# Per-column value scales at the start of the quantised cross-attention block: the vector engine's share of the turn, reduce and spread exchange

A Trainium2 kernel in raw Bass, reviewed for correctness before it was run.

## The reference

~~~python
import numpy as np
import jax
import jax.numpy as jnp
def _softmax(x, axis=-1):
    return jax.nn.softmax(x, axis=axis)
def _gelu(x):
    return jax.nn.gelu(x, approximate=True)
def _silu(x):
    return jax.nn.silu(x)
def _sigmoid(x):
    return jax.nn.sigmoid(x)
def _layernorm(x, axis=-1, eps=1e-05):
    m = jnp.mean(x, axis=axis, keepdims=True)
    v = jnp.var(x, axis=axis, keepdims=True)
    return (x - m) / jnp.sqrt(v + eps)
def _scatter_add(tgt, idx, src, axis=0):
    return tgt.at[idx].add(src)
def _segment_sum(src, seg, n):
    return jax.ops.segment_sum(src, seg, n)
kernel_name = 'mk_perceiver_d1_seqx_r2_7e8c6c'
def setup_inputs(seed: int=0):
    np.random.seed(seed)
    _w = jnp.asarray
    def _rec_inputs():
        import jax
        import jax.numpy as jnp
        _rk = jax.random.key(seed)
        x = 7.22e-05 + 1 * jax.random.normal(jax.random.fold_in(_rk, 1), (4, 128, 1024), jnp.float32)
        _lenS = 128 - jax.random.randint(jax.random.fold_in(_rk, 7), (4,), 0, max(1, 128 // 4) + 1, jnp.int32)
        _lenS2 = 2048 - jax.random.randint(jax.random.fold_in(_rk, 8), (4,), 0, max(1, 2048 // 4) + 1, jnp.int32)
        _ctx_2048P = jax.random.normal(jax.random.fold_in(_rk, 11), (4, 16, 1024), jnp.float32)
        _ctx_2048c = jax.random.dirichlet(jax.random.fold_in(_rk, 511), 0.3 * jnp.ones((16,), jnp.float32), (4, 2048))
        _ctx_2048t = jnp.einsum('bsk,bkd->bsd', _ctx_2048c, _ctx_2048P)
        _ctx_2048t = _ctx_2048t * jax.lax.rsqrt(jnp.mean(jnp.square(_ctx_2048t)) + 1e-12) * 0.953939
        ctx_2048 = -0.000514642 + 1.00011 * (_ctx_2048t + 0.3 * jax.random.normal(jax.random.fold_in(_rk, 611), (4, 2048, 1024), jnp.float32))
        return (x, ctx_2048)
    x, ctx_2048 = _rec_inputs()
    def _L0_xattn_setup():
        import jax, jax.numpy as jnp
        import numpy as np
        D_MODEL = 1024
        NUM_HEADS = 16
        HEAD_DIM = D_MODEL // NUM_HEADS
        def _fq_sym(x, axis):
            s = jnp.max(jnp.abs(x), axis=axis, keepdims=True) / 127.0
            s = jnp.maximum(s, 1e-08)
            q = jnp.clip(jnp.round(x / s), -127.0, 127.0) * s
            return x + jax.lax.stop_gradient(q - x)
        def _fq_unsigned(x, axis):
            s = jnp.max(x, axis=axis, keepdims=True) / 255.0
            s = jnp.maximum(s, 1e-08)
            q = jnp.clip(jnp.round(x / s), 0.0, 255.0) * s
            return x + jax.lax.stop_gradient(q - x)
        key = jax.random.key(seed)
        ks = jax.random.split(key, 8)
        B, N, M, C = (2, 1024, 256, D_MODEL)
        return {'x': jax.random.normal(ks[0], (B, N, C), jnp.float32), 'cond': jax.random.normal(ks[1], (B, M, C), jnp.float32), 'Wq': jax.random.normal(ks[2], (C, C), jnp.float32) * 0.02, 'bq': jnp.zeros((C,), jnp.float32), 'Wkv': jax.random.normal(ks[3], (C, 2 * C), jnp.float32) * 0.02, 'bkv': jnp.zeros((2 * C,), jnp.float32), 'Wp': jax.random.normal(ks[4], (C, C), jnp.float32) * 0.02, 'bp': jnp.zeros((C,), jnp.float32)}
    _L0_xattn_all = _L0_xattn_setup()
    _L0_xattn_in = {k: v for k, v in _L0_xattn_all.items() if k in ('Wq', 'bq', 'Wkv', 'bkv', 'Wp', 'bp')}
    del _L0_xattn_all
    def _L0_attn_setup():
        import jax, jax.numpy as jnp
        import numpy as np
        N_HEADS = 16
        def _rope_tables(seq_len, head_dim, dtype=jnp.float32):
            pos = jnp.arange(seq_len, dtype=jnp.float32)[:, None]
            exps = -jnp.arange(0, head_dim, 2, dtype=jnp.float32) / head_dim
            thetas = jnp.repeat(jnp.power(10000.0, exps), 2)
            angles = pos * thetas[None, :]
            return (jnp.cos(angles).astype(dtype), jnp.sin(angles).astype(dtype))
        def _apply_rope(x, cos, sin):
            x_even = x[..., 0::2]
            x_odd = x[..., 1::2]
            x_rot = jnp.stack((-x_odd, x_even), axis=-1).reshape(x.shape)
            return x * cos[None, :, None, :] + x_rot * sin[None, :, None, :]
        key = jax.random.key(seed)
        ks = jax.random.split(key, 5)
        B, S, E = (2, 1024, 1024)
        scale = 1.0 / np.sqrt(E)
        return {'x': jax.random.normal(ks[0], (B, S, E), dtype=jnp.float32), 'Wq': jax.random.normal(ks[1], (E, E), dtype=jnp.float32) * scale, 'bq': jnp.zeros((E,), dtype=jnp.float32), 'Wk': jax.random.normal(ks[2], (E, E), dtype=jnp.float32) * scale, 'bk': jnp.zeros((E,), dtype=jnp.float32), 'Wv': jax.random.normal(ks[3], (E, E), dtype=jnp.float32) * scale, 'bv': jnp.zeros((E,), dtype=jnp.float32), 'Wo': jax.random.normal(ks[4], (E, E), dtype=jnp.float32) * scale, 'bo': jnp.zeros((E,), dtype=jnp.float32)}
    _L0_attn_all = _L0_attn_setup()
    _L0_attn_in = {k: v for k, v in _L0_attn_all.items() if k in ('Wq', 'bq', 'Wk', 'bk', 'Wv', 'bv', 'Wo', 'bo')}
    del _L0_attn_all
    def _L0_ffn_setup():
        import jax, jax.numpy as jnp
        import numpy as np
        _FP4_LUT = jnp.array([0.0, 0.5, 1.0, 1.5, 2.0, 3.0, 4.0, 6.0, -0.0, -0.5, -1.0, -1.5, -2.0, -3.0, -4.0, -6.0], dtype=jnp.float32)
        GROUP_SIZE = 128
        EPS = 1e-06
        def _dequant_fp4(packed_i32, scales_f16, group_size):
            out_f, in_p = packed_i32.shape
            w = packed_i32.astype(jnp.uint32)
            shifts = jnp.arange(8, dtype=jnp.uint32) * 4
            nib = w[:, :, None] >> shifts & jnp.uint32(15)
            vals = _FP4_LUT[nib.astype(jnp.int32)].reshape(out_f, in_p * 8)
            s = scales_f16.astype(jnp.float32).T
            s_full = jnp.repeat(s, group_size, axis=1)
            return vals * s_full
        key = jax.random.key(seed)
        k1, k2, k3, k4, k5 = jax.random.split(key, 5)
        B, S, H, I = (4, 1024, 1024, 2816)
        x = jax.random.normal(k1, (B, S, H), dtype=jnp.float32)
        gate_up_packed = jax.random.randint(k2, (2 * I, H // 8), 0, 2147483647, dtype=jnp.int32)
        gate_up_scales = jax.random.uniform(k3, (H // GROUP_SIZE, 2 * I), dtype=jnp.float32).astype(jnp.float16)
        down_packed = jax.random.randint(k4, (H, I // 8), 0, 2147483647, dtype=jnp.int32)
        down_scales = jax.random.uniform(k5, (I // GROUP_SIZE, H), dtype=jnp.float32).astype(jnp.float16)
        return {'x': x, 'gate_up_packed': gate_up_packed, 'gate_up_scales': gate_up_scales, 'down_packed': down_packed, 'down_scales': down_scales}
    _L0_ffn_all = _L0_ffn_setup()
    _L0_ffn_in = {k: v for k, v in _L0_ffn_all.items() if k in ('gate_up_packed', 'gate_up_scales', 'down_packed', 'down_scales')}
    del _L0_ffn_all
    return {'x': x, 'ctx_2048': ctx_2048, 'L0_xattn_Wq': _L0_xattn_in['Wq'], 'L0_xattn_bq': _L0_xattn_in['bq'], 'L0_xattn_Wkv': _L0_xattn_in['Wkv'], 'L0_xattn_bkv': _L0_xattn_in['bkv'], 'L0_xattn_Wp': _L0_xattn_in['Wp'], 'L0_xattn_bp': _L0_xattn_in['bp'], 'L0_attn_Wq': _L0_attn_in['Wq'], 'L0_attn_bq': _L0_attn_in['bq'], 'L0_attn_Wk': _L0_attn_in['Wk'], 'L0_attn_bk': _L0_attn_in['bk'], 'L0_attn_Wv': _L0_attn_in['Wv'], 'L0_attn_bv': _L0_attn_in['bv'], 'L0_attn_Wo': _L0_attn_in['Wo'], 'L0_attn_bo': _L0_attn_in['bo'], 'L0_ffn_gate_up_packed': _L0_ffn_in['gate_up_packed'], 'L0_ffn_gate_up_scales': _L0_ffn_in['gate_up_scales'], 'L0_ffn_down_packed': _L0_ffn_in['down_packed'], 'L0_ffn_down_scales': _L0_ffn_in['down_scales']}
def reference(x, ctx_2048, L0_xattn_Wq, L0_xattn_bq, L0_xattn_Wkv, L0_xattn_bkv, L0_xattn_Wp, L0_xattn_bp, L0_attn_Wq, L0_attn_bq, L0_attn_Wk, L0_attn_bk, L0_attn_Wv, L0_attn_bv, L0_attn_Wo, L0_attn_bo, L0_ffn_gate_up_packed, L0_ffn_gate_up_scales, L0_ffn_down_packed, L0_ffn_down_scales):
    import jax
    import jax.numpy as jnp
    def _L0_xattn_ref(x, cond, Wq, bq, Wkv, bkv, Wp, bp):
        import jax, jax.numpy as jnp
        import numpy as np
        D_MODEL = 1024
        NUM_HEADS = 16
        HEAD_DIM = D_MODEL // NUM_HEADS
        def _fq_sym(x, axis):
            s = jnp.max(jnp.abs(x), axis=axis, keepdims=True) / 127.0
            s = jnp.maximum(s, 1e-08)
            q = jnp.clip(jnp.round(x / s), -127.0, 127.0) * s
            return x + jax.lax.stop_gradient(q - x)
        def _fq_unsigned(x, axis):
            s = jnp.max(x, axis=axis, keepdims=True) / 255.0
            s = jnp.maximum(s, 1e-08)
            q = jnp.clip(jnp.round(x / s), 0.0, 255.0) * s
            return x + jax.lax.stop_gradient(q - x)
        B, N, C = x.shape
        H, hd = (NUM_HEADS, HEAD_DIM)
        q = (x @ Wq + bq).reshape(1, B * N, H, hd)
        kv = (cond @ Wkv + bkv).reshape(1, -1, 2, H, hd)
        k, v = (kv[:, :, 0], kv[:, :, 1])
        scale = 1.0 / np.sqrt(hd).astype(np.float32)
        q = jnp.transpose(q * scale, (0, 2, 1, 3))
        k = jnp.transpose(k, (0, 2, 1, 3))
        v = jnp.transpose(v, (0, 2, 1, 3))
        q = _fq_sym(q, axis=-1)
        k = _fq_sym(k, axis=-1)
        v = _fq_sym(v, axis=2)
        attn = jnp.einsum('bhqd,bhkd->bhqk', q, k)
        attn = jax.nn.softmax(attn.astype(jnp.float32), axis=-1)
        attn = _fq_unsigned(attn, axis=-1)
        out = jnp.einsum('bhqk,bhkd->bhqd', attn, v)
        out = jnp.transpose(out, (0, 2, 1, 3)).reshape(B, N, C)
        return out @ Wp + bp
    def _L0_attn_ref(x, Wq, bq, Wk, bk, Wv, bv, Wo, bo):
        import jax, jax.numpy as jnp
        import numpy as np
        N_HEADS = 16
        def _rope_tables(seq_len, head_dim, dtype=jnp.float32):
            pos = jnp.arange(seq_len, dtype=jnp.float32)[:, None]
            exps = -jnp.arange(0, head_dim, 2, dtype=jnp.float32) / head_dim
            thetas = jnp.repeat(jnp.power(10000.0, exps), 2)
            angles = pos * thetas[None, :]
            return (jnp.cos(angles).astype(dtype), jnp.sin(angles).astype(dtype))
        def _apply_rope(x, cos, sin):
            x_even = x[..., 0::2]
            x_odd = x[..., 1::2]
            x_rot = jnp.stack((-x_odd, x_even), axis=-1).reshape(x.shape)
            return x * cos[None, :, None, :] + x_rot * sin[None, :, None, :]
        B, S, E = x.shape
        H = N_HEADS
        D = E // H
        cos, sin = _rope_tables(S, D, x.dtype)
        q = (x @ Wq + bq).reshape(B, S, H, D)
        k = (x @ Wk + bk).reshape(B, S, H, D)
        v = (x @ Wv + bv).reshape(B, S, H, D)
        q = _apply_rope(q, cos, sin)
        k = _apply_rope(k, cos, sin)
        scores = jnp.einsum('bshd,bthd->bhst', q, k) / jnp.sqrt(jnp.asarray(D, x.dtype))
        causal = jnp.triu(jnp.ones((S, S), dtype=bool), k=1)
        scores = jnp.where(causal[None, None], -jnp.inf, scores)
        attn = jax.nn.softmax(scores, axis=-1)
        out = jnp.einsum('bhst,bthd->bshd', attn, v).reshape(B, S, E)
        return out @ Wo + bo
    def _L0_ffn_ref(x, gate_up_packed, gate_up_scales, down_packed, down_scales):
        import jax, jax.numpy as jnp
        import numpy as np
        _FP4_LUT = jnp.array([0.0, 0.5, 1.0, 1.5, 2.0, 3.0, 4.0, 6.0, -0.0, -0.5, -1.0, -1.5, -2.0, -3.0, -4.0, -6.0], dtype=jnp.float32)
        GROUP_SIZE = 128
        EPS = 1e-06
        def _dequant_fp4(packed_i32, scales_f16, group_size):
            out_f, in_p = packed_i32.shape
            w = packed_i32.astype(jnp.uint32)
            shifts = jnp.arange(8, dtype=jnp.uint32) * 4
            nib = w[:, :, None] >> shifts & jnp.uint32(15)
            vals = _FP4_LUT[nib.astype(jnp.int32)].reshape(out_f, in_p * 8)
            s = scales_f16.astype(jnp.float32).T
            s_full = jnp.repeat(s, group_size, axis=1)
            return vals * s_full
        I = gate_up_packed.shape[0] // 2
        w_gu = _dequant_fp4(gate_up_packed, gate_up_scales, GROUP_SIZE)
        w_down = _dequant_fp4(down_packed, down_scales, GROUP_SIZE)
        gate_up = jnp.einsum('bsh,oh->bso', x, w_gu)
        gate, up = (gate_up[..., :I], gate_up[..., I:])
        h = jax.nn.silu(gate) * up
        y = jnp.einsum('bsi,hi->bsh', h, w_down)
        rms = jnp.sqrt(jnp.mean(y * y, axis=-1, keepdims=True) + EPS)
        return y / rms
    x = x + _L0_xattn_ref(_layernorm(x, axis=-1), ctx_2048, L0_xattn_Wq, L0_xattn_bq, L0_xattn_Wkv, L0_xattn_bkv, L0_xattn_Wp, L0_xattn_bp)
    x = x + _L0_attn_ref(_layernorm(x, axis=-1), L0_attn_Wq, L0_attn_bq, L0_attn_Wk, L0_attn_bk, L0_attn_Wv, L0_attn_bv, L0_attn_Wo, L0_attn_bo)
    x = x + _L0_ffn_ref(_layernorm(x, axis=-1), L0_ffn_gate_up_packed, L0_ffn_gate_up_scales, L0_ffn_down_packed, L0_ffn_down_scales)
    return x
_drawn_inputs = setup_inputs
def setup_inputs(seed=0):
    import zlib
    import numpy as np
    out = dict(_drawn_inputs(seed))
    spreads = {'L0_xattn_bq': (0.0, 0.8),
     'L0_xattn_bkv': (0.0, 0.1),
     'L0_xattn_bp': (0.0, 0.1),
     'L0_attn_bq': (0.0, 0.329),
     'L0_attn_bk': (0.0, 0.633),
     'L0_attn_bv': (0.0, 0.1),
     'L0_attn_bo': (0.0, 0.1)}
    factors = {}
    for name, (base, spread) in spreads.items():
        noise = np.random.default_rng([zlib.crc32(name.encode()), seed]).standard_normal(out[name].shape)
        drawn = base * np.exp(spread * noise) if base else spread * noise
        out[name] = jnp.asarray(drawn.astype(out[name].dtype))
    for name, factor in factors.items():
        out[name] = (out[name] * factor).astype(out[name].dtype)
    return out
~~~

## The kernel before

This version deadlocked:

~~~text
DeadlockException: Deadlock detected!
simulate(): machine quiescent with 45 timeline(s) still parked — deadlock:
  core 0 I-10242: parked on SemWait { wait: SyncWait { sync_type: semaphore, id: 151, ant_name: Some("at_filled"), wait_mode: sem_ge_imm, wait_value: Some(3), wait_reg: None }, receive_overhead_ns: 7 }
  core 0 I-10244: parked on DeviceAcquire { device: Engine { engine: DVE, component: WAIT_STAGE }, role: OTHER, parts: DeviceParts { mask: 65535, mode: 0 } }
  core 0 I-11324: parked on SemWait { wait: SyncWait { sync_type: semaphore, id: 146, ant_name: Some("vs_spread"), wait_mode: sem_ge_imm, wait_value: Some(1), wait_reg: None }, receive_overhead_ns: 8 }
  core 0 I-11326: parked on DeviceAcquire { device: Engine { engine: Activation, component: WAIT_STAGE }, role: OTHER, parts: DeviceParts { mask: 65535, mode: 0 } }
  core 0 I-11329: parked on DeviceAcquire { device: Engine { engine: Activation, component: WAIT_STAGE }, role: OTHER, parts: DeviceParts { mask: 65535, mode: 0 } }
  core 0 I-1855: parked on SemWait { wait: SyncWait { sync_type: semaphore, id: 155, ant_name: Some("at_exp"), wait_mode: sem_ge_imm, wait_value: Some(5), wait_reg: None }, receive_overhead_ns: 0 }
  core 0 I-2270: parked on SemWait { wait: SyncWait { sync_type: semaphore, id: 147, ant_name: Some("vs_ready"), wait_mode: sem_ge_imm, wait_value: Some(2), wait_reg: None }, receive_overhead_ns: 35 }
[cut]
~~~

Parts that the change does not touch are left out, as marked.

~~~python
from contextlib import ExitStack
import numpy as np
import concourse.bass as bass
from concourse import mybir
ALU = mybir.AluOpType
ACT = mybir.ActivationFunctionType
AX = mybir.AxisListType
F32 = mybir.dt.float32
F16 = mybir.dt.float16
U16 = mybir.dt.uint16
I32 = mybir.dt.int32
P = 128
B, S, D = 4, 128, 1024
T = B * S // P
HEADS, HD = 16, 64
KD = D // P
HALF = 512
NKV = 4 * 2048
KVT = NKV // P
X_SCALE, W_SCALE, K_SCALE = 16.0, 256.0, 64.0
UNSCALE = 1.0 / (X_SCALE * W_SCALE)
MAGIC = 1.5 * 2.0 ** 23
LEVELS = 127.0
LN_EPS, RMS_EPS = 1e-5, 1e-6
INNER = 2816
WORD = 8
NB = 3
GROUP_ROWS = 16
GROUPS = P // GROUP_ROWS
NCH_UP, NCH = NB * WORD // 2, NB * WORD // 2 + 2 * NB
NIBBLE = [4 * (m % 2) + m // 2 for m in range(WORD)]
SC_SCALE = 4096.0
NIB_SCALE = 2.0 ** -14
PROB_UNIT = 2.0 ** 24
H_SCALE = 2.0 ** -10
def flat_bcast(row, n):
    return row.rearrange("(a n) -> a n", a=1).to_broadcast((P, n))
class Chip:
# ... lines 39 to 45 left out
    def sem(self, name):
        return self.all.enter_context(self.nc.semaphore(name))
    def sb(self, ctx, name, shape, dt):
        return ctx.enter_context(self.nc.sbuf_tensor(name, shape, dt))
    def ps(self, ctx, name, shape, dt):
        return ctx.enter_context(self.nc.psum_tensor(name, shape, dt))
# ... lines 52 to 75 left out
def rsqrt_steps(nc, dve, done, n, root_ready, roots, var, root, tmp, rstd):
    dve.wait_ge(root_ready, roots)
    nc.vector.reciprocal(tmp, root).then_inc(done, 1)
    dve.wait_ge(done, n + 1)
    nc.vector.tensor_tensor(tmp, tmp, var, ALU.mult).then_inc(done, 1)
# ... lines 81 to 84 left out
    dve.wait_ge(done, n + 4)
    nc.vector.reciprocal(rstd, tmp).then_inc(done, 1)
    dve.wait_ge(done, n + 5)
def row_stats_of(chip, ctx):
# ... lines 89 to 92 left out
class Turner:
    STEPS = 3 * T + 5
# ... lines 95 to 262 left out
class Queries:
# ... lines 264 to 268 left out
    def vector(self, dve):
        nc = self.nc
        nc.vector.tensor_scalar(self.q[:], self.q[:], HD ** -0.5, None, ALU.mult).then_inc(self.scaled, 1)
        dve.wait_ge(self.scaled, 1)
        nc.vector.tensor_reduce(self.amax[:], self.q[:].rearrange("p t (h d) -> p t h d", d=HD), AX.X, ALU.max,
                                apply_absolute_value=True).then_inc(self.scaled, 1)
        dve.wait_ge(self.scaled, 2)
        nc.vector.tensor_scalar(self.scale[:], self.amax[:], 1.0 / LEVELS, 1e-8, ALU.mult, ALU.max)\
            .then_inc(self.scaled, 1)
        dve.wait_ge(self.scaled, 3)
        nc.vector.reciprocal(self.inv[:], self.scale[:]).then_inc(self.scaled, 1)
        nc.vector.tensor_scalar(self.exp_scale[:].rearrange("p h t -> p t h"), self.scale[:], 1.0 / K_SCALE, None,
                                ALU.mult).then_inc(self.scaled, 1)
# ... lines 282 to 298 left out
def keys_and_values(chip, ctx_d, rows, rows_loaded, w_hi, w_lo, bias, kt_d, v_d, vmax, ident16, queries, q_t, heads):
    nc = chip.nc
    NC = 2 * D // HALF
    vmax_cleared = chip.sem("kv_vmax_cleared")
    with ExitStack() as ctx:
# ... lines 304 to 323 left out
        LAST_PAIR = KVT // 2 - 1
        STEPS = 6
# ... lines 326 to 436 left out
        def _(dve):
# ... lines 438 to 446 left out
            def quantise(u, s):
                n = STEPS * u
                dve.wait_ge(taken, NC * u + 2)
                nc.vector.tensor_reduce(amax[:], heads_of(key[s][:]), AX.X, ALU.max,
                                        apply_absolute_value=True).then_inc(step, 1)
                dve.wait_ge(step, n + 1)
                nc.vector.tensor_scalar(scale[:], amax[:], 1.0 / LEVELS, 1e-8, ALU.mult, ALU.max).then_inc(step, 1)
                dve.wait_ge(step, n + 2)
                nc.vector.reciprocal(inv[:], scale[:]).then_inc(step, 1)
                nc.vector.tensor_scalar(scale64[:], scale[:], K_SCALE, None, ALU.mult).then_inc(step, 1)
                dve.wait_ge(step, n + 4)
# ... lines 458 to 476 left out
            def value_max(u, s, start):
                if not start:
                    dve.wait_ge(v_ready, u)
                dve.wait_ge(abs_ready, u + 1)
                nc.vector.tensor_tensor(vmax, vabs[:], vmax, ALU.max).then_inc(v_ready, 1)
            def body(i, first, last):
                for s in range(2):
# ... lines 484 to 528 left out
def attend_quantised(chip, q_t, exp_scale, heads, v_scale, col, twice, o, ident32, ident16, x_d, x, stores):
    nc = chip.nc
    SLOTS = 2 * T
    SC = 1024
    CH = NKV // SC
    GB = SC // P
    EC = NKV // 2
    PAIRS = HEADS // 2
    AHEAD = 2
    LN_TOP = float(np.log(255.0))
    ORDER = (2, 3, 6, 7, 4, 0, 1, 5)
    BANK = (0, 1, 0)
    TAIL = 3 * SC
    QUARTERS = ((1, 3), (2, 0))
    vmax = v_scale[:, 1, :]
    vs_turned, vs_step, vs_reduced = chip.sem("vs_turned"), chip.sem("vs_steps"), chip.sem("vs_reduced")
    vs_spread, scales_ready = chip.sem("vs_spread"), chip.sem("vs_ready")
    q_ready, v_quantised = chip.sem("at_q_ready"), chip.sem("at_v_quant")
# ... lines 547 to 555 left out
    with ExitStack() as ctx:
# ... lines 557 to 582 left out
        outp = [outp_banks[:, j, 0:T * HD].rearrange("p (t d) -> p t d", d=HD) for j in range(2)]
        spread = [turn_banks[:].rearrange("p j b n -> p (j b n)").bitcast(F32), outp_banks[:].rearrange("p j n -> p (j n)")]
        block = ctx.enter_context(nc.Block())
        def each_pair(eng, body):
# ... lines 587 to 634 left out
        @block.gpsimd
        def _(pool):
            pool.sem_inc(o_moved, MOVED0)
            rounder = magic[:].unsqueeze(2).to_broadcast((P, KVT, HD))
            nc.gpsimd.memset(magic[:], MAGIC).then_inc(magic_set, 1)
            pool.wait_ge(magic_set, 1)
            def fetch(head, j):
                nc.gpsimd.tensor_copy(q_pair[j][:], q_t[:, bass.ds(head, 1), :].rearrange("p a n -> p (a n)"))\
                    .then_inc(q_ready, 1)
                nc.gpsimd.tensor_copy(qs_pair[j][:], exp_scale[:, bass.ds(head, 1), :].rearrange("p a n -> p (a n)"))\
                    .then_inc(q_ready, 1)
                pool.wait_ge(scales_ready, 2)
                nc.gpsimd.tensor_copy(vs_pair[j][:], v_scale[:, 0, bass.ds(head * HD, HD)]).then_inc(v_step, 1)
                nc.gpsimd.tensor_copy(vi_head[:], v_scale[:, 1, bass.ds(head * HD, HD)]).then_inc(v_step, 1)
                pool.wait_ge(v_step, 4 * head + 2)
                pool.wait_ge(v_loaded, 16 * head + 16)
                nc.gpsimd.tensor_tensor(v_raw, v_raw, vi_head[:].unsqueeze(1).to_broadcast((P, KVT, HD)),
                                        ALU.mult).then_inc(v_step, 1)
                pool.wait_ge(v_step, 4 * head + 3)
                nc.gpsimd.tensor_tensor(v_raw, v_raw, rounder, ALU.add).then_inc(v_step, 1)
                pool.wait_ge(v_step, 4 * head + 4)
                nc.gpsimd.tensor_tensor(v_int[j], v_raw, rounder, ALU.subtract).then_inc(v_quantised, 1)
            def move_out(i, j):
                head = 2 * i + j
                pool.wait_ge(o_taken, TAKEN0 + head + 1)
                nc.gpsimd.tensor_tensor(o[:, :, bass.ds(head * HD, HD)], o_pair[j][:],
                                        vs_pair[j][:].unsqueeze(1).to_broadcast((P, T, HD)), ALU.mult).then_inc(o_moved, 1)
            fetch(0, 0)
            fetch(1, 1)
            def body(i, first, last):
                for j in range(2):
                    move_out(i, j)
                    if not last:
                        fetch(2 * i + 2 + j, j)
            each_pair(pool, body)
            pool.wait_ge(o_moved, MOVED0 + HEADS)
        @block.tensor
        def _(pe):
            for j in range(2):
                pe.sem_inc(dma_turned[j], DMA0)
                pe.sem_inc(tail_turned[j], DMA0)
            pe.sem_inc(turned, TURNED0)
            pe.sem_inc(summed, SUMMED0)
            pe.sem_inc(dma_summed, DSUM0)
            pe.sem_inc(tail_summed, DSUM0)
            def scores(h, n, pos):
                n, c = n % SLOTS, ORDER[pos]
                j, t = n // T, n % T
                pe.wait_ge(copied, COPIED0 + h * CH + pos - 1)
                for b in range(SC // HALF):
                    cols = slice(c * SC + b * HALF, c * SC + (b + 1) * HALF)
                    last = nc.tensor.matmul(score[pos % 2][:, b * HALF:(b + 1) * HALF], q_pair[j][:, t * P:(t + 1) * P],
                                            kt[j][:, cols], start=True, stop=True)
                last.then_inc(filled, 1)
            def turns(g, n, k):
                if k == 0:
                    pe.wait_ge(exp_done, EXP0 + 2 * g + 2)
                    pe.wait_ge(out_s, OUT0 + 3 * g)
                elif k == 2:
                    pe.wait_ge(out_s, OUT0 + 3 * g + 1)
                for b in range(GB):
                    at = k * SC + b * P
                    last = nc.tensor.transpose(turn[BANK[k]][:, b, :], prob[n % 2][1][:, at:at + P].bitcast(F16),
                                               ident16[:])
                last.then_inc(turned, 1)
            def sums(g, n, k):
                pe.wait_ge(out_s, OUT0 + 3 * g + k + 1)
                for b in range(GB):
                    last = nc.tensor.matmul(outp[n // T][:, n % T, :], probt[k][:, b, :],
                                            v_int[n // T][:, EC // P + k * GB + b, :], start=False, stop=False)
                last.then_inc(summed, 1)
            def tail_sums(i, g, n):
                pe.wait_ge(tail_turned[n % 2], DMA0 + 16 * (i * (SLOTS // 2) + n // 2 + 1))
                for b in range(GB):
                    last = nc.tensor.matmul(outp[n // T][:, n % T, :], probt_tail[n % 2][:, b, :],
                                            v_int[n // T][:, 7 * GB + b, :], start=False, stop=False)
                last.then_inc(tail_summed, 1)
            def dma_sums(i, g, n, half):
                if half == 0:
                    if n % T == 0:
                        head = 2 * i + n // T
                        pe.wait_ge(v_quantised, head + 1)
                        pe.wait_ge(o_taken, TAKEN0 + head + 1 - 2)
                    pe.wait_ge(dma_turned[n % 2], DMA0 + 16 * (i * (SLOTS // 2) + n // 2 + 1))
                for b in range(half * 2 * GB, (half + 1) * 2 * GB):
                    last = nc.tensor.matmul(outp[n // T][:, n % T, :], probt_dma[n % 2][:, b, :], v_int[n // T][:, b, :],
                                            start=(b == 0), stop=(b == 4 * GB - 1))
                if half == 1:
                    last.then_inc(dma_summed, 1)
            def inputs_ready(i, n):
                if n % T == 0:
                    k, j = n // SLOTS, (n % SLOTS) // T
                    pe.wait_ge(kt_loaded[j], (i + k) * 64 + (96, 64)[j])
                    pe.wait_ge(q_ready, 4 * (i + k) + 2 * j + 2)
            def finish_slot(i, n, c):
                ii, m = (i, n - 1) if n else (i - 1, SLOTS - 1)
                g = i * SLOTS + n - 1
                if c == 0:
                    turns(g, m, 0)
                    turns(g, m, 1)
                elif c == 3:
                    dma_sums(ii, g, m, 0)
                elif c == 4:
                    turns(g, m, 2)
                elif c == 5:
                    sums(g, m, 0)
                    sums(g, m, 1)
                elif c == 6:
                    sums(g, m, 2)
                    tail_sums(ii, g, m)
                elif c == 7:
                    dma_sums(ii, g, m, 1)
            def body(i, first, last):
                for n in range(SLOTS):
                    for c in range(CH):
                        ahead, pos = (n + 1, c + AHEAD) if c + AHEAD < CH else (n + 2, c + AHEAD - CH)
                        if not (last and ahead >= SLOTS):
                            if pos == 0:
                                inputs_ready(i, ahead)
                            scores(i * SLOTS + ahead, ahead, pos)
                        if not (first and n == 0):
                            finish_slot(i, n, c)
            for k in range(KD):
                last = nc.tensor.transpose(spread[1][:, k * P:(k + 1) * P], vmax[:, k * P:(k + 1) * P], ident32[:])
            last.then_inc(vs_turned, 1)
            inputs_ready(0, 0)
            for c in range(CH + AHEAD):
                scores(c // CH, c // CH, c % CH)
                if c == 1:
                    pe.wait_ge(vs_reduced, 1)
                    for q in range(2):
                        for k in range(KD):
                            last = nc.tensor.transpose(spread[q][:, k * P:(k + 1) * P],
                                                       col[:, q, k:k + 1].to_broadcast((P, P)), ident32[:])
                        last.then_inc(vs_spread, 1)
            pe.wait_ge(scales_ready, 2)
            for i in range(PAIRS):
                body(i, i == 0, i == PAIRS - 1)
            for c in range(CH):
                finish_slot(PAIRS, 0, c)
        @block.vector
        def _(dve):
            dve.sem_inc(copied, COPIED0)
            dve.sem_inc(inv_step, INV0)
            dve.sem_inc(o_taken, TAKEN0)
            def copy(i, n, pos):
                h, c = i * SLOTS + n, ORDER[pos]
                if c in (2, 3):
                    dve.wait_ge(exp_done, EXP0 + 2 * (h - 2) + 1)
                elif c in (6, 7):
                    dve.wait_ge(exp_done, EXP0 + 2 * (h - 2) + 2)
                elif c == 4:
                    dve.wait_ge(turned, TURNED0 + 3 * (h - 2) + 2)
                elif c == 5:
                    dve.wait_ge(turned, TURNED0 + 3 * (h - 2) + 3)
                    dve.wait_ge(tail_turned[n % 2], DMA0 + 16 * (i * (SLOTS // 2) + n // 2))
                else:
                    dve.wait_ge(dma_turned[n % 2], DMA0 + 16 * (i * (SLOTS // 2) + n // 2))
                dve.wait_ge(filled, h * CH + pos + 1)
                nc.vector.tensor_scalar(sc[n % 2][:, c * SC:(c + 1) * SC], score[pos % 2][:], 1.0, None, ALU.mult, ALU.max,
                                        accum_out=part_max[n % 2][:, c:c + 1]).then_inc(copied, 1)
            def find_max(h, n):
                dve.wait_ge(copied, COPIED0 + (h + 1) * CH)
                nc.vector.tensor_reduce(neg_max[n % 2][:], part_max[n % 2][:], AX.X, ALU.max, negate=True)\
                    .then_inc(bias_step, 1)
            def make_bias(h, n):
                dve.wait_ge(bias_step, h + 1)
                j, t = (n % SLOTS) // T, n % T
                nc.vector.tensor_scalar(bias[n % 2][:], neg_max[n % 2][:], qs_pair[j][:, t:t + 1], LN_TOP,
                                        ALU.mult, ALU.add).then_inc(bias_ready, 1)
            def total_sum(head, j):
                dve.wait_ge(exp_done, EXP0 + 2 * T * (head + 1))
                nc.vector.tensor_reduce(total[j][:], part_sum[j][:], AX.X, ALU.add).then_inc(inv_step, 1)
            def inverse(head, j):
                dve.wait_ge(inv_step, INV0 + 2 * head + 1)
                nc.vector.reciprocal(inv[j][:], total[j][:]).then_inc(inv_step, 1)
            def output(head, j):
                dve.wait_ge(inv_step, INV0 + 2 * head + 2)
                dve.wait_ge(dma_summed, DSUM0 + T * (head + 1))
                dve.wait_ge(o_moved, MOVED0 + head + 1 - 2)
                nc.vector.tensor_tensor(o_pair[j][:], outp[j], inv[j][:].unsqueeze(2).to_broadcast((P, T, HD)),
                                        ALU.mult).then_inc(o_taken, 1)
            def body(i, first, last):
                for n in range(SLOTS):
                    g = i * SLOTS + n
                    for c in range(CH):
                        ahead, pos = (n + 1, c + AHEAD) if c + AHEAD < CH else (n + 2, c + AHEAD - CH)
                        if not (last and ahead >= SLOTS):
                            copy(i, ahead, pos)
                        done = None if n % T > 1 or first and n < 2 else 2 * i - 1 + n // T
                        j = (n // T + 1) % 2
                        if done is not None and n % T == 0 and c == 5:
                            total_sum(done, j)
                        if done is not None and n % T == 0 and c == 6:
                            inverse(done, j)
                        if done is not None and n % T == 1 and c == 0:
                            output(done, j)
                        if c == 5 and not (last and ahead >= SLOTS):
                            find_max(i * SLOTS + ahead, ahead)
                            make_bias(i * SLOTS + ahead, ahead)
            for c in range(CH + AHEAD):
                copy(0, c // CH, c % CH)
                if c == CH - 1:
                    dve.wait_ge(q_ready, 2)
                    find_max(0, 0)
                    make_bias(0, 0)
            for stored, count in stores:
                dve.wait_ge(stored, count)
            each_pair(dve, body)
            total_sum(HEADS - 1, 1)
            inverse(HEADS - 1, 1)
            output(HEADS - 1, 1)
            dve.wait_ge(o_taken, TAKEN0 + HEADS)
        @block.scalar
        def _(act):
            act.sem_inc(exp_done, EXP0)
            act.sem_inc(out_s, OUT0)
            for q in range(2):
                act.wait_ge(vs_spread, q + 1)
                nc.scalar.activation(v_scale[:, q, :], spread[q], ACT.Copy).then_inc(scales_ready, 1)
            for stored, count in stores:
                act.wait_ge(stored, count)
            def exps(i, g, n, e):
                j, t = n // T, n % T
                if e == 0:
                    act.wait_ge(bias_ready, g + 1)
                    if t == 0:
                        act.wait_ge(inv_step, INV0 + 2 * (2 * i + j - 2) + 1)
                nc.scalar.activation(prob[n % 2][e], sc[n % 2][:, e * EC:(e + 1) * EC], ACT.Exp, bias=bias[n % 2][:],
                                     scale=qs_pair[j][:, t:t + 1], accum_out=part_sum[j][:, t, e:e + 1])\
                    .then_inc(exp_done, 1)
            def turned_out(g, k):
                act.wait_ge(turned, TURNED0 + 3 * g + k + 1)
                act.wait_ge(summed, SUMMED0 + 3 * (g - 1) + k + 1)
                nc.scalar.activation(probt[k][:].bitcast(U16), turn[BANK[k]][:].bitcast(U16), ACT.Copy).then_inc(out_s, 1)
            def body(i, first, last):
                for n in range(SLOTS):
                    g = i * SLOTS + n
                    exps(i, g, n, 0)
                    if not (first and n == 0):
                        for k in range(3):
                            turned_out(g - 1, k)
                    exps(i, g, n, 1)
            each_pair(act, body)
            for k in range(3):
                turned_out(HEADS * T - 1, k)
            act.wait_ge(out_s, OUT0 + 3 * HEADS * T)
    chip.loads += 1
def rotate(nc, pool, y, step, n, cos, sin, swapped):
    for t in range(T):
        rows = heads_of(y[:, t, :])
        pairs, out = (a.rearrange("p r (i e) -> p r i e", e=2) for a in (rows, swapped[:, t]))
        table = sin.rearrange("p (i e) -> p i e", e=2)
        for e in range(2):
            nc.gpsimd.tensor_tensor(out[:, :, :, e], pairs[:, :, :, 1 - e],
                                    table[:, :, e].unsqueeze(1).to_broadcast((P, HEADS, HD // 2)),
                                    ALU.mult).then_inc(step, 1)
    pool.wait_ge(step, n + 2 * T)
    for t in range(T):
        rows = heads_of(y[:, t, :])
        nc.gpsimd.tensor_tensor(rows, rows, cos.unsqueeze(1).to_broadcast((P, HEADS, HD)),
                                ALU.mult).then_inc(step, 1)
    pool.wait_ge(step, n + 3 * T)
    for t in range(T):
        rows = heads_of(y[:, t, :])
        nc.gpsimd.tensor_tensor(rows, rows, swapped[:, t], ALU.add).then_inc(step, 1)
    pool.wait_ge(step, n + 4 * T)
    return n + 4 * T
def attend_causal(chip, y_q, y_k, y_v, mask, o, ident32):
    nc = chip.nc
    turned, q_out, k_out = chip.sem("ca_turned"), chip.sem("ca_q_out"), chip.sem("ca_k_out")
    scored, masked, maxed = chip.sem("ca_scored"), chip.sem("ca_masked"), chip.sem("ca_maxed")
    exps_done, p_turned, p_out = chip.sem("ca_exp"), chip.sem("ca_p_turned"), chip.sem("ca_p_out")
    summed, inv_ready, o_ready = chip.sem("ca_summed"), chip.sem("ca_inv"), chip.sem("ca_o")
    HG = 4
    groups = [(t, c) for t in range(T) for c in range(HEADS // HG)]
    G = len(groups)
    def head_of(c, j):
        return 2 * HG * (c // 2) + 2 * j + c % 2
    with ExitStack() as ctx:
        q_t = chip.sb(ctx, "ca_qt", [P, KD, T * P], F32)
        k_t = chip.sb(ctx, "ca_kt", [P, KD, T * P], F32)
        s = [chip.sb(ctx, f"ca_s{j}", [P, HG, P], F32) for j in range(2)]
        p_t = [chip.sb(ctx, f"ca_pt{j}", [P, HG, P], F32) for j in range(2)]
        neg_max = [chip.sb(ctx, f"ca_nm{j}", [P, HG], F32) for j in range(2)]
        total = [chip.sb(ctx, f"ca_tot{j}", [P, HG], F32) for j in range(2)]
        inv = [chip.sb(ctx, f"ca_inv{j}", [P, HG], F32) for j in range(2)]
        with ExitStack() as tctx:
            bq = [chip.ps(tctx, f"ca_bq{n}", [P, 4, P], F32) for n in range(2)]
            bk = [chip.ps(tctx, f"ca_bk{n}", [P, 4, P], F32) for n in range(2)]
            block = tctx.enter_context(nc.Block())
            units = [(t, h) for t in range(T) for h in range(2)]
            @block.tensor
            def _(pe):
                for n, (t, h) in enumerate(units):
                    if n >= 2:
                        pe.wait_ge(q_out, n - 1)
                        pe.wait_ge(k_out, n - 1)
                    for y, bank in ((y_q, bq), (y_k, bk)):
                        for k in range(4):
                            at = (4 * h + k) * P
                            last = nc.tensor.transpose(bank[n % 2][:, k, :], y[:, t, at:at + P], ident32[:])
                    last.then_inc(turned, 1)
            @block.scalar
            def _(act):
                for n, (t, h) in enumerate(units):
                    act.wait_ge(turned, n + 1)
                    nc.scalar.activation(q_t[:, 4 * h:4 * h + 4, t * P:(t + 1) * P], bq[n % 2][:], ACT.Copy)\
                        .then_inc(q_out, 1)
            @block.vector
            def _(dve):
                for n, (t, h) in enumerate(units):
                    dve.wait_ge(turned, n + 1)
                    nc.vector.tensor_copy(k_t[:, 4 * h:4 * h + 4, t * P:(t + 1) * P], bk[n % 2][:])\
                        .then_inc(k_out, 1)
                dve.wait_ge(k_out, len(units))
        score = [chip.ps(ctx, f"ca_score{n}", [P, HG, P], F32) for n in range(2)]
        turn = [chip.ps(ctx, f"ca_turn{n}", [P, HG, P], F32) for n in range(2)]
        outp = [chip.ps(ctx, f"ca_outp{n}", [P, HG, P], F32) for n in range(2)]
        block = ctx.enter_context(nc.Block())
        @block.tensor
        def _(pe):
            def scores(g):
                t, c = groups[g]
                if g >= 2:
                    pe.wait_ge(masked, g - 1)
                for j in range(HG):
                    h = head_of(c, j)
                    rows, tok = slice(HD * (h % 2), HD * (h % 2) + HD), slice(t * P, (t + 1) * P)
                    last = nc.tensor.matmul(score[g % 2][:, j, :], q_t[rows, h // 2, tok], k_t[rows, h // 2, tok],
                                            start=True, stop=True)
                last.then_inc(scored, 1)
            def turns(g):
                pe.wait_ge(exps_done, HG * (g + 1))
                if g >= 2:
                    pe.wait_ge(p_out, g - 1)
                for j in range(HG):
                    last = nc.tensor.transpose(turn[g % 2][:, j, :], s[g % 2][:, j, :], ident32[:])
                last.then_inc(p_turned, 1)
            def sums(g):
                t, c = groups[g]
                pe.wait_ge(p_out, g + 1)
                if g >= 2:
                    pe.wait_ge(o_ready, g - 1)
                for j in range(HG):
                    h = head_of(c, j)
                    last = nc.tensor.matmul(outp[g % 2][:, j, 0:HD], p_t[g % 2][:, j, :], y_v[:, t, h * HD:(h + 1) * HD],
                                            start=True, stop=True)
                last.then_inc(summed, 1)
            scores(0)
            for g in range(G):
                if g + 1 < G:
                    scores(g + 1)
                turns(g)
                if g >= 1:
                    sums(g - 1)
            sums(G - 1)
        @block.vector
        def _(dve):
            def masks(g):
                dve.wait_ge(scored, g + 1)
                if g >= 2:
                    dve.wait_ge(p_turned, g - 1)
                nc.vector.scalar_tensor_tensor(out=s[g % 2][:], in0=score[g % 2][:], scalar=HD ** -0.5,
                                               in1=mask[:].unsqueeze(1).to_broadcast((P, HG, P)), op0=ALU.mult,
                                               op1=ALU.add).then_inc(masked, 1)
                dve.wait_ge(masked, g + 1)
                nc.vector.tensor_reduce(neg_max[g % 2][:], s[g % 2][:], AX.X, ALU.max, negate=True).then_inc(maxed, 1)
            def outputs(g):
                t, c = groups[g]
                dve.wait_ge(summed, g + 1)
                nc.vector.reciprocal(inv[g % 2][:], total[g % 2][:]).then_inc(inv_ready, 1)
                dve.wait_ge(inv_ready, g + 1)
                nc.vector.tensor_tensor(
                    o[:, t, :].rearrange("p (c h e d) -> p c h e d", h=HG, e=2, d=HD)[:, c // 2, :, c % 2, :],
                    outp[g % 2][:, :, 0:HD], inv[g % 2][:].unsqueeze(2).to_broadcast((P, HG, HD)),
                    ALU.mult).then_inc(o_ready, 1)
            masks(0)
            for g in range(G):
                if g + 1 < G:
                    masks(g + 1)
                if g >= 1:
                    outputs(g - 1)
            outputs(G - 1)
            dve.wait_ge(o_ready, G)
        @block.scalar
        def _(act):
            def exps(g):
                act.wait_ge(maxed, g + 1)
                if g >= 2:
                    act.wait_ge(inv_ready, g - 1)
                for j in range(HG):
                    nc.scalar.activation(s[g % 2][:, j, :], s[g % 2][:, j, :], ACT.Exp, bias=neg_max[g % 2][:, j:j + 1],
                                         accum_out=total[g % 2][:, j:j + 1]).then_inc(exps_done, 1)
            def turned_out(g):
                act.wait_ge(p_turned, g + 1)
                if g >= 2:
                    act.wait_ge(summed, g - 1)
                nc.scalar.activation(p_t[g % 2][:], turn[g % 2][:], ACT.Copy).then_inc(p_out, 1)
            exps(0)
            for g in range(G):
# ... lines 1036 to 1038 left out
MAGNITUDE, SIGN = 0x0E000E00, 0x80008000 - (1 << 32)
COARSE = 0xFFFCFFFC - (1 << 32)
def shift_of(bits):
    return (ALU.logical_shift_left, bits) if bits >= 0 else (ALU.logical_shift_right, -bits)
class Weights:
    STEPS = 11
# ... lines 1045 to 1079 left out
def feed_forward(chip, turning, xt_hi, xt_lo, words_d, scales_d, x, y, out_d):
    nc = chip.nc
    QC = 2
    COLS = QC * P
    BLOCK = WORD // QC
    down = [(half, b) for half in range(2) for b in range(NB)]
    LOADS = [(0, 1), (1, 4), (4, 8), (8, 12), (12, 16), (16, 18)]
    UP_OUT = 1.0 / (X_SCALE * SC_SCALE * NIB_SCALE)
    DOWN_OUT = 1.0 / (H_SCALE * SC_SCALE * NIB_SCALE)
    UP_SUMMED = QC * NCH_UP
# ... lines 1090 to 1250 left out
def build(nc, a, out_d):
    chip = Chip(nc)
    kt_d = nc.dram_tensor("keys_turned", (HEADS, P, NKV), F16, kind="Internal").ap()
    v_d = nc.dram_tensor("values", (HEADS, P, KVT, HD), F32, kind="Internal").ap()
# ... lines 1255 to 1259 left out
    with chip.all, ExitStack() as whole:
# ... lines 1261 to 1266 left out
        with ExitStack() as cross:
# ... lines 1268 to 1271 left out
            vmax = v_scale[:, 1, :]
            col = chip.sb(cross, "vs_col", [P, 2, KD], F32)
            heads = HeadLoads(chip, kt_d, v_d, x[:].rearrange("p t n -> p (t n)").bitcast(F16))
            with ExitStack() as c:
# ... lines 1276 to 1295 left out
                stores = keys_and_values(chip, a["ctx"], rows, ctx_loaded, w_hi, w_lo, kv_bias, kt_d, v_d, vmax,
                                         ident16, queries, q_t, heads)
            attend_quantised(chip, q_t, exp_scale, heads, v_scale, col, twice, o, ident32, ident16, x_d, x, stores)
        stats = row_stats_of(chip, whole)
        with ExitStack() as c:
# ... lines 1301 to 1338 left out
def kernel(x, ctx_2048, L0_xattn_Wq, L0_xattn_bq, L0_xattn_Wkv, L0_xattn_bkv, L0_xattn_Wp, L0_xattn_bp,
# ... lines 1340 to 1380 left out
    for name, v in arrays.items():
        feeds[f"in_{name}"] = v = np.ascontiguousarray(v)
        aps[name] = nc.dram_tensor(f"in_{name}", v.shape, mybir.dt.from_np(v.dtype), kind="ExternalInput").ap()
    out_d = nc.dram_tensor("out", (B, S, D), F32, kind="ExternalOutput").ap()
# ... lines 1385 to 1388 left out
~~~

## The change

The attention block needs one int8 scale per value column, which is the maximum over all context rows. The tensor engine turns the per-partition maxima `vmax` into PSUM. The vector engine now reduces them to `col`, forms scale and reciprocal, folds in `PROB_UNIT`, and signals `vs_reduced`. The tensor engine can then spread both rows over all partitions, the scalar engine copies them into `v_scale`, and the score pipeline goes on. This supplies the signal that the tensor engine was parked on.

~~~diff
--- before.py
+++ after.py
@@ -831,8 +831,18 @@
                             output(done, j)
                         if c == 5 and not (last and ahead >= SLOTS):
                             find_max(i * SLOTS + ahead, ahead)
                             make_bias(i * SLOTS + ahead, ahead)
+            dve.wait_ge(vs_turned, 1)
+            nc.vector.tensor_reduce(col[:, 0, :], spread[1].rearrange("p (k n) -> p k n", n=P), AX.X, ALU.max)\
+                .then_inc(vs_step, 1)
+            dve.wait_ge(vs_step, 1)
+            nc.vector.tensor_scalar(col[:, 0, :], col[:, 0, :], 1.0 / LEVELS, 1e-8, ALU.mult, ALU.max)\
+                .then_inc(vs_step, 1)
+            dve.wait_ge(vs_step, 2)
+            nc.vector.reciprocal(col[:, 1, :], col[:, 0, :]).then_inc(vs_step, 1)
+            dve.wait_ge(vs_step, 3)
+            nc.vector.tensor_scalar(col[:, 0, :], col[:, 0, :], PROB_UNIT, None, ALU.mult).then_inc(vs_reduced, 1)
             for c in range(CH + AHEAD):
                 copy(0, c // CH, c % CH)
                 if c == CH - 1:
                     dve.wait_ge(q_ready, 2)
~~~

## The check

The check is the build for the chip, then a run in the instruction-level simulator with its race detector on. The run must end, and the outputs must be finite and agree with the reference within bounds. The ways it can end:

A. it passes
B. a data race: two accesses to the same memory (SBUF, PSUM or DRAM) that nothing orders, a PSUM bank conflict among them
C. a semaphore race: a wait that different increments can meet, or an increment or clear that is not ordered with a wait and can change what the wait sees
D. deadlock or hang: instructions wait on each other for ever, whether the build finds the cycle, the simulator stops, or the run times out
E. NaN or inf turns up in an output or on the way
F. wrong values: finite, but they differ from the reference by more than the check allows
G. a read of memory that was never written or still holds another tile's data, or an access out of bounds
H. the build refuses the kernel: no space, an operand or instruction that the hardware rules do not allow, or a check of the builder such as low-precision accumulation
I. the chip stops the program with an error

## The review, before the run

**Why the earlier version stopped.** The tensor engine waits at `pe.wait_ge(vs_reduced, 1)` after two score groups, and no instruction shown incremented `vs_reduced`. The dump agrees: vector at `at_filled` >= 3, scalar at `vs_spread` >= 1, a Pool-side wait at `vs_ready` >= 2. The new block is the missing producer.

**Position and cycles.** The vector engine now waits `vs_turned` >= 1 before its first copy. The tensor engine increments it on its opening transposes, before `inputs_ready(0, 0)` and before any wait on `copied`. Scores 0 and 1 need `copied` >= COPIED0-1 and COPIED0, and `dve.sem_inc(copied, COPIED0)` comes before the new wait. After `vs_reduced`, both spreads are issued and score 2 needs one copy, which the vector engine can now make. The ten prologue copies need only starting credits of `exp_done`, `turned` and the DMA semaphores. The scalar engine adds its `exp_done` credit before it waits on `vs_spread`. No cycle is found.

**Counts.** `vs_step` rises 1, 2, 3 through the reduce, scale and reciprocal, and is waited on at 1, 2, 3. The fourth instruction increments `vs_reduced` once. `vs_spread` and `scales_ready` reach 2 each. All of this runs once, outside `each_pair`, and each of these semaphores has one incrementing engine.

**`col`.** Every dependent vector instruction waits on its predecessor's semaphore, which the Trainium skill's VectorE page requires even on one engine. The in-place multiply of `col[:, 0, :]` waits for `vs_step` >= 3, so the reciprocal has already read the unmultiplied scale. The tensor engine reads both rows after `vs_reduced`, which implies that the reciprocal is finished. `col` is allocated in `cross`, outside the scope of `keys_and_values`, so it cannot overlay tiles whose stores are still in flight.

**PSUM.** `spread[1]` is the two `outp` banks and `spread[0]` the two `turn` banks. The reduce reads `spread[1]` while the tensor engine writes only the score banks. The second write of `spread[1]` follows `vs_reduced`, hence the reduce. While the scalar engine reads `spread[0]`, the tensor engine writes other banks. `pe.wait_ge(scales_ready, 2)` keeps `turns` and `dma_sums` off both until they are copied out. This meets the bank-by-quadrant rule on the skill's PSUM page.

**`vmax` alias.** `vmax` is `v_scale[:, 1, :]`, which the scalar engine overwrites. That write waits for `vs_spread` >= 2, after the opening transposes in the tensor engine's order. Pool reads `v_scale` only after `scales_ready` >= 2.

**Shapes and numerics.** `spread[1]` is [128, 1024], viewed as [128, 8, 128]. After the turn, the partition is the column within group k and n is the source partition, so the X reduction gives the column maximum into [128, 8]. `vmax` holds absolute values, so a plain max is enough. The scale is max/127 with floor 1e-8, as in the reference. The inverse is taken before the factor 2^24. Probabilities are integer codes seen as fp16 subnormals (code × 2^-24), so `PROB_UNIT` belongs in `vs_pair` and not in `vi_head`. Division by the exp sum then equals `round(255 e/emax) * emax/(255 * sum)`.

**Pipeline behind it.** Pool's `v_step` makes four increments per head against waits 4h+2, 4h+3 and 4h+4. `q_ready` makes four per pair against 4(i+k)+2j+2. Score bank reuse waits for the copy two positions back. The copy of chunk 4 needs two turns of slot h-2, issued at c=0 before its scores at c=2. Chunk 5 needs the third turn, issued at c=4 before c=5. `start` on one slot's sums clears the bits of the whole bank, but slots finish in sequence.

**Least trusted place.** Vector prologue copies write `sc`, `part_max` and `bias` before `for stored, count in stores`. If one of these overlays a value tile whose store is in flight, the detector reports a race. The key stores are probably ordered through `kt_loaded` and `filled`; the allocation lines are not shown. The earlier run made its first copies, Pool writes and key loads without a reported race, but everything after score 2 in this arrangement is untested.

Chances: A 0.75, B 0.10, C 0.02, D 0.04, E 0.01, F 0.04, G 0.02, H 0.015, I 0.005.

Forecast: A.

## The result

The version failed with a data race.

~~~text
RaceCondition: Single-core race (core 0)
WRITE(at_vs0) without proper synchronization with prior op READ(at_vs0) which is Pool instruction #38, but this WRITE is only synchronized with Pool instructions through #36.
Prior Instruction I-2292 :  PL TensorTensor wait:S[at_o_taken]>=3 out=[dt.float32@o_set:[[4096, 128], [1024, 4], [1, 64]]] in=[dt.float32@at_o0_set:[[256, 128], [1, 256]], dt.float32@at_vs0_set:[[64, 128], [0, 4], [1, 64]]] op=AluOpType.mult  update:S[at_o_moved]++1
Current Instruction I-2296 :  PL TensorCopy wait:S[vs_ready]>=2 out=[dt.float32@at_vs0_set:[[64, 128], [1, 64]]] in=[dt.float32@v_scale_set+128:[[2048, 128], [1, 64]]]  update:S[at_v_steps]++1
~~~

## The repair

A later version passed the same check. Against the failing version:

~~~diff
--- before.py
+++ after.py
@@ -638,18 +638,19 @@
             rounder = magic[:].unsqueeze(2).to_broadcast((P, KVT, HD))
             nc.gpsimd.memset(magic[:], MAGIC).then_inc(magic_set, 1)
             pool.wait_ge(magic_set, 1)
             def fetch(head, j):
                 nc.gpsimd.tensor_copy(q_pair[j][:], q_t[:, bass.ds(head, 1), :].rearrange("p a n -> p (a n)"))\
                     .then_inc(q_ready, 1)
                 nc.gpsimd.tensor_copy(qs_pair[j][:], exp_scale[:, bass.ds(head, 1), :].rearrange("p a n -> p (a n)"))\
                     .then_inc(q_ready, 1)
                 pool.wait_ge(scales_ready, 2)
+                pool.wait_ge(o_moved, MOVED0 + head + 1 - 2)
                 nc.gpsimd.tensor_copy(vs_pair[j][:], v_scale[:, 0, bass.ds(head * HD, HD)]).then_inc(v_step, 1)
                 nc.gpsimd.tensor_copy(vi_head[:], v_scale[:, 1, bass.ds(head * HD, HD)]).then_inc(v_step, 1)
                 pool.wait_ge(v_step, 4 * head + 2)
                 pool.wait_ge(v_loaded, 16 * head + 16)
                 nc.gpsimd.tensor_tensor(v_raw, v_raw, vi_head[:].unsqueeze(1).to_broadcast((P, KVT, HD)),
                                         ALU.mult).then_inc(v_step, 1)
                 pool.wait_ge(v_step, 4 * head + 3)
                 nc.gpsimd.tensor_tensor(v_raw, v_raw, rounder, ALU.add).then_inc(v_step, 1)
                 pool.wait_ge(v_step, 4 * head + 4)
~~~

## Why

**The fault.** Pool reuses `vs_pair[j]` with nothing to say that its last reader has finished. In `move_out`, Pool multiplies by `vs_pair[j][:].unsqueeze(1).to_broadcast((P, T, HD))` and increments `o_moved`. In `fetch`, called next with the same `j`, Pool overwrites that buffer: `nc.gpsimd.tensor_copy(vs_pair[j][:], v_scale[:, 0, bass.ds(head * HD, HD)])`. The loop puts the two back to back:

- `move_out(i, j)`
- `fetch(2 * i + 2 + j, j)`

Between the read and the overwrite stand two copies, into `q_pair[j]` and `qs_pair[j]`, and one wait, `pool.wait_ge(scales_ready, 2)`. That semaphore reaches 2 once, at the start, and shows nothing about `move_out`. No wait on `o_moved` lies between them. Pool's only wait on it is `pool.wait_ge(o_moved, MOVED0 + HEADS)`, after the last pair.

**Which trip.** The prior instruction writes `o_set` with no offset, so its head is 0. The current one reads `v_scale_set+128`, and 128 is 2 × HD, so its head is 2. This is `body` with i = 0, j = 0: `move_out(0, 0)` and then `fetch(2, 0)`. The wait `at_o_taken>=3` is TAKEN0 + 0 + 1, which makes TAKEN0 2.

**Why synchronised only through #36.** Going back from `move_out(0, 0)` as #38, the Pool compute instructions are the subtract of `fetch(1, 1)` as #37 and its add as #36. Pool waited for that add through `pool.wait_ge(v_step, 4 * head + 4)`, which is 8. It waited for neither the subtract nor `move_out`. The wait on `o_taken` does not help, because it is satisfied before `move_out` reads. The numbering is a count from the code that fits the message; the tool does not label #36 or #37.

**Relation to the change.** The vector block added here is not at fault. It produces `vs_reduced`, which lets `scales_ready` reach 2 and Pool go on. In the earlier version `vs_ready` never reached 2, so no fetch could pass `pool.wait_ge(scales_ready, 2)`. The second use of `vs_pair[0]` was never reached, and the missing order was already in the code.

**The repair.** It is one added line: `pool.wait_ge(o_moved, MOVED0 + head + 1 - 2)`, before the copy into `vs_pair[j]`.

- Heads 0 and 1 wait for MOVED0 - 1 and MOVED0, which `pool.sem_inc(o_moved, MOVED0)` already supplies.
- Head 2 waits for MOVED0 + 1, reached when `move_out` of head 0 completes.
- Head h waits for MOVED0 + h - 1, which means the moves of heads 0 to h - 2. The last of these is the previous reader of the same `vs_pair[j]`.

All those moves come earlier in Pool's own order, so the wait cannot close a cycle. In the code printed, only Pool increments `o_moved`. The line orders the overwrite after the completed read, so it cures the missing order and does not merely quiet the check. The version with it passed, so the vector block needed no further change.

**Not settled.** The run stopped at the first race, so the failing version's output values were not seen. The body of `each_pair` is not printed, but the trip identified needs only its first call.

## On a chip

Harm on a chip is not shown and looks unlikely. The Trainium skill's GPSIMD reference says that Pool core k serves partitions 16k to 16k+15 of every instruction and starts the next after its own share; the read and the overwrite of `vs_pair[0]` use the same partitions, with two copies between them. The page's measured stale case crosses cores and says nothing of this same-core overwrite, so what is certain is only that the checker objects.

## The review in hindsight

The review missed the fault and gave B 0.10, for a different place: the vector prologue copies against stores in flight. The step nearest to it is "Pool's `v_step` makes four increments per head against waits 4h+2, 4h+3 and 4h+4." That balance is correct, but it covers `vi_head`, `v_raw` and the write of `vs_pair[j]`, not the read in `move_out`. Nobody asked which wait frees `vs_pair[j]` for its next head.

The review had stated a rule close to the one it needed, that a dependent vector instruction waits "even on one engine", and for `col` had checked an overwrite after a read in that way. For Pool's `vs_pair[j]` it named no such order.

Listing the readers of `vs_pair` would have shown it. `move_out` is the reader, its only signal is `o_moved`, and Pool waits on that only after `each_pair`. The vector engine does wait on it before reusing `o_pair[j]`, with `dve.wait_ge(o_moved, MOVED0 + head + 1 - 2)`, and the repair adds the same expression on Pool.

The comfort drawn from "The earlier run made its first copies, Pool writes and key loads without a reported race" does not reach this buffer, and the review itself called everything after score 2 untested. That run could not pass the `scales_ready` wait, so no `vs_pair` buffer was written even once.

## What to carry to other kernels

When a change removes a deadlock, review all the code that now runs for the first time, above all the second use of each double buffer. For each such buffer, name the last reader and the wait or explicit drain that shows, before the overwrite, that the reader has finished, even when reader and writer are on one engine. A wait on the reader's input semaphore, or on a signal that was already met before the read, does not show that the reader has finished.
